# A change to a kernel

A Trainium2 kernel in raw Bass. Each change is traced through the code before it is run; then its result is given, and at the end why.

## The inputs

From the reference program:

~~~python
kernel_name = 'mk_conv_seq_d2_conv_nhwc512_r2_66afb5'
~~~

The reference program's inputs, by name, type and shape:

~~~text
x: float32 [2, 32, 32, 256]
L0_conv_gamma: float32 [256]
L0_conv_beta: float32 [256]
L0_conv_wq: float32 [256, 256]
L0_conv_bq: float32 [256]
L0_conv_wk: float32 [256, 256]
L0_conv_bk: float32 [256]
L0_conv_wv: float32 [256, 256]
L0_conv_bv: float32 [256]
L0_conv_wp: float32 [256, 256]
L0_conv_bp: float32 [256]
L1_conv_gn_gamma: float32 [256]
L1_conv_gn_beta: float32 [256]
L1_conv_wq: float32 [256, 256]
L1_conv_bq: float32 [256]
L1_conv_wk: float32 [256, 256]
L1_conv_bk: float32 [256]
L1_conv_wv: float32 [256, 256]
L1_conv_bv: float32 [256]
L1_conv_wo: float32 [256, 256]
L1_conv_bo: float32 [256]
~~~

## The kernel

This version passes the check below. Parts that the changes do not touch are left out, as marked.

~~~python
from contextlib import ExitStack
import concourse.bass as bass
from concourse import mybir
F32 = mybir.dt.float32
F32R = mybir.dt.float32r
ALU = mybir.AluOpType
ACT = mybir.ActivationFunctionType
AX_X = mybir.AxisListType.X
P = 128
GROUPS = 32
EPS = (1e-5, 1e-6)
BANK = 512
VECTORS = ("gamma", "beta", "bv", "bq", "bk", "bp")
WIDE = VECTORS[3:6]
def two_attention_layers(nc, x, layers, vectors, out):
    IMAGES, N, C = x.shape
    LAYERS = len(layers)
    UNITS = IMAGES * LAYERS
    KC = C // P
    NB = N // P
    HALVES = N // BANK
    CHUNKS = UNITS * HALVES
    QB = BANK // P
    SQ = 32
    BLOCKS = BANK // SQ
# ... lines 26 to 30 left out
    WX = C + 2
    VX = 2 * C + 2
    SCALE = C ** -0.5
    NV = len(VECTORS)
    NR = NB // 2
    TQ = KC * HALVES
    RING = 7
    TILES = 12
# ... lines 39 to 73 left out
    with ExitStack() as ctx:
        def sb(name, shape, dt=F32, stack=ctx):
            return stack.enter_context(nc.sbuf_tensor(name, shape, dt))
# ... lines 77 to 80 left out
        ident = sb("ident", [P, P])
# ... lines 82 to 85 left out
        A_hi = sb("A_hi", [P, LAYERS, KC, C], F32R)
        A_lo = sb("A_lo", [P, LAYERS, KC, C], F32R)
        Wx_hi = sb("Wx_hi", [P, LAYERS, KC, WX], F32R)
        Wx_lo = sb("Wx_lo", [P, LAYERS, KC, WX], F32R)
        U0, D0, NATT = 0, KC, KC + 1
        att = sb("att", [P, LAYERS, NATT])
        eps = sb("eps", [P, LAYERS])
        ones = sb("ones", [P, P], F32R)
        out_bias = sb("out_bias", [P, LAYERS, C])
        moved = sb("moved", [P, KC, NB, QUARTERS, SQ])
        xraw = sb("xraw", [P, KC, N])
        xn_hi = sb("xn_hi", [P, KC, N], F32R)
        xn_lo = sb("xn_lo", [P, KC, N], F32R)
        t_hi = sb("t_hi", [P, KC, N], F32R)
        t_lo = sb("t_lo", [P, KC, N], F32R)
        V = [sb(f"V{i}", [P, NB, VX], F32R) for i in range(2)]
        w_row = sb("w_row", [P, NB])
        R = sb("R", [P, BANK])
        neg_max = sb("neg_max", [P, QB])
        neg_less = sb("neg_less", [P, QB])
        neg_shift = sb("neg_shift", [P, QB])
        folded = sb("folded", [P, 2, BLOCKS])
        w_query = sb("w_query", [2 * SQ, HALVES, BLOCKS])
        spread = sb("spread", [P, BLOCKS])
        S = sb("S", [P, TILES, BANK])
# ... lines 111 to 127 stand in the diff
                     for l in range(LAYERS) for k in ("wq", "wk", "wv", "wp")}
            vec_rows = sb("vec_rows", [LAYERS * NV, C], stack=early)
            wide = sb("wide", [P, LAYERS, len(WIDE), C], stack=early)
            wqT = sb("wqT", [P, LAYERS, KC, C], stack=early)
            wkT_bk = sb("wkT_bk", [P, LAYERS, KC, C + 1], stack=early)
            wvT = sb("wvT", [P, LAYERS, KC, C], stack=early)
            products = sb("products", [P, LAYERS, NATT, C], stack=early)
            weighted = sb("weighted", [P, LAYERS, KC, C], stack=early)
            weighted_hi = sb("weighted_hi", [P, LAYERS, C], F32R, stack=early)
            weighted_lo = sb("weighted_lo", [P, LAYERS, C], F32R, stack=early)
        P_hi = sb("P_hi", [P, P_TILES, BANK], F32R)
        P_lo = sb("P_lo", [P, P_TILES, BANK], F32R)
        ring = [ps(f"ring{i}") for i in range(RING)]
        X = ps("X")
        def bank_of(*tile):
            return ring[ring_place[tile] % RING]
        ld_x = [[sem(f"ld_x{b}_{r}") for r in range(NR)] for b in range(IMAGES)]
        ld_w = {(l, k): sem(f"ld_{k}{l}") for l in range(LAYERS) for k in ("wq", "wk", "wv", "wp")}
        st_x = [[sem(f"st_x{b}_{r}") for r in range(NR)] for b in range(IMAGES)]
        mv_x = {(v, r): sem(f"mv_x{v}_{r}") for v in range(1, UNITS) for r in range(NR)}
        ld_vec = sem("ld_vec")
        ld_wide = [sem(f"ld_wide{l}") for l in range(LAYERS)]
# ... lines 150 to 158 left out
        pe_vec = sem("pe_vec")
        pe_wT = sem("pe_wT")
        pe_A = sem("pe_A")
        pe_Wx = sem("pe_Wx")
        pe_oa = sem("pe_oa")
        pe_xT = sem("pe_xT")
        pe_gm = sem("pe_gm")
        pe_gv = sem("pe_gv")
        pe_t = sem("pe_t")
# ... lines 168 to 174 left out
        ac_Wx = sem("ac_Wx")
        ac_xT = sem("ac_xT")
        ac_xn = sem("ac_xn")
        ac_xh = sem("ac_xh")
        ac_t = sem("ac_t")
# ... lines 180 to 184 left out
        dv_vec = sem("dv_vec")
        dv_A = sem("dv_A")
        dv_Wx = sem("dv_Wx")
        dv_ob = sem("dv_ob")
        dv_att = sem("dv_att")
        dv_turn = sem("dv_turn")
        dv_bn = sem("dv_bn")
        dv_stat = sem("dv_stat")
        dv_xn = sem("dv_xn")
        dv_xl = sem("dv_xl")
# ... lines 195 to 200 left out
        dv_shift = sem("dv_shift")
        dv_D = sem("dv_D")
        dv_inv = sem("dv_inv")
        dv_O = sem("dv_O")
        def mean_bank(v):
# ... lines 206 to 212 stand in the diff
        def wait_for_x_low(engine, v, quarters):
            if v < IMAGES:
                engine.wait_ge(dv_xl, v * TQ + quarters)
            else:
                engine.wait_ge(po_xl, (v - IMAGES) * TQ + quarters)
        block = ctx.enter_context(nc.Block())
        @block.sync
        def _(sp):
            def load_image(b):
                for r in range(NR):
                    sp.dma_start(xnat[:, b, 2 * r:2 * r + 2, :], x_rows[b, :, 2 * r:2 * r + 2, :]
                                 ).then_inc(ld_x[b][r], 16)
            def load_weights(l, names):
                for name in names:
                    sp.dma_start(w_raw[l, name][:], layers[l][name].rearrange("(k p) d -> p k d", p=P)
                                 ).then_inc(ld_w[l, name], 16)
            def load_wide(l):
# ... lines 230 to 241 stand in the diff
                pieces = source.rearrange("(t j) (k a c) -> k a j t c", j=SQ, k=KC, c=SQ)
                place = moved[:, :, :, :, :].rearrange("p k i g c -> p k (i g) c")
                tokens = slice(2 * QUARTERS * r, 2 * QUARTERS * (r + n))
                for k in range(KC):
                    for a in range(QUARTERS):
                        sp.dma_start(place[a * SQ:(a + 1) * SQ, k, tokens, :], pieces[k, a, :, tokens, :]
                                     ).then_inc(mv_x[v, r], 16)
            load_moved(1, 0, NR)
            load_image(1)
            for b in range(IMAGES):
                for r, n in ((0, 2), (2, 1), (3, 1)):
# ... lines 253 to 255 left out
                    sp.wait_ge(dv_turn, b * NR + r + n)
# ... lines 257 to 265 left out
        def _(pool):
            nc.gpsimd.memset(ident[:], 1.0).then_inc(po_const, 1)
# ... lines 268 to 279 left out
            def power(v):
                pool.wait_ge(dv_stat, v * STAT + VARE)
                nc.gpsimd.tensor_tensor(r0[:], var_e[:], minus_half[:], ALU.pow).then_inc(po_r0, 1)
            def weighted_rows(l):
                r = l * NV + VECTORS.index("bv")
                pool.wait_ge(ld_w[l, "wp"], 16)
                for k in range(KC):
                    nc.gpsimd.tensor_scalar(weighted[:, l, k, :], w_raw[l, "wp"][:, k, :], vec_cols[:, k, r:r + 1],
                                            None, ALU.mult).then_inc(po_bv, 1)
# ... lines 289 to 294 left out
                nc.gpsimd.tensor_tensor(weighted_lo[:, l, :], weighted[:, l, 0, :], weighted_hi[:, l, :].bitcast(F32),
                                        ALU.subtract).then_inc(po_bv, 1)
            def residual(u, i):
                if u == 0:
                    pool.wait_ge(pe_xT, i // 2 + 1)
# ... lines 300 to 304 left out
                nc.gpsimd.tensor_tensor(rows, rows, out_bias[:, u // IMAGES, :], ALU.add).then_inc(po_resid, 1)
            def p_low(c, kb):
                pool.wait_ge(ac_P, c * NB + kb + 1)
                nc.gpsimd.tensor_tensor(P_lo[:, exp_of(c, kb), :], S[:, tile_of(c, kb), :],
                                        P_hi[:, exp_of(c, kb), :].bitcast(F32), ALU.subtract).then_inc(po_P, 1)
# ... lines 310 to 323 left out
            def x_low(v, q):
                h, k = divmod(q, KC)
                cols = slice(h * BANK, (h + 1) * BANK)
                pool.wait_ge(ac_xh, v * TQ + q + 1)
                nc.gpsimd.tensor_tensor(xn_lo[:, k, cols], xraw[:, k, cols], xn_hi[:, k, cols].bitcast(F32),
                                        ALU.subtract).then_inc(po_xl, 1)
            pool.wait_ge(dv_const, 1)
            pool.wait_ge(dv_vec, 1)
            for l in range(LAYERS):
                nc.gpsimd.tensor_copy(wkT_bk[:, l, :, C], vec_cols[:, :, l * NV + VECTORS.index("bk")]
# ... lines 334 to 338 left out
            for u in range(UNITS):
# ... lines 340 to 346 left out
                if 0 < u < UNITS - 1:
                    power(u + 1)
                    for q in range(TQ):
                        x_low(u + 1, q)
                for kb in range(NB):
                    p_low(2 * u + 1, kb)
        @block.scalar
# ... lines 354 to 360 stand in the diff
                bank, dst = ((ring[4], wqT[:, l]), (ring[5], wkT_bk[:, l, :, 0:C]), (X, wvT[:, l]))[n]
                act.wait_ge(pe_wT, 3 * l + n + 1)
                nc.scalar.copy(dst, bank[:, :].rearrange("p (k c) -> p k c", k=KC)).then_inc(ac_wT, 1)
            def A_high(l, k):
                bank = ring[4 * l + k]
                act.wait_ge(pe_A, KC * l + k + 1)
                nc.scalar.activation(A_hi[:, l, k, :], bank[:, 0:C], ACT.Identity, scale=SCALE)
# ... lines 368 to 375 stand in the diff
                act.wait_ge(dv_stat, v * STAT + SHIFT)
                cols = slice(h * BANK, (h + 1) * BANK)
                nc.scalar.activation(xraw[:, k, cols], xraw[:, k, cols], ACT.Identity, bias=shift[:, k:k + 1],
# ... lines 379 to 411 stand in the diff
                                     bias=att[:, u // IMAGES, U0 + k:U0 + k + 1]).then_inc(ac_t, 1)
            def v_high(u, m):
                if u >= 2:
                    act.wait_ge(pe_O, 2 * (u - 1) * QB)
                act.wait_ge(pe_V, u * NB + m + 1)
                nc.scalar.copy(V[u % 2][:, m, 0:C], bank_of("V", u, m)[:, 0:C]).then_inc(ac_V, 1)
            def score_copy(c, kb):
# ... lines 419 to 421 left out
                nc.scalar.copy(S[:, tile_of(c, kb), :], bank_of("S", c, kb)[:]).then_inc(ac_S, 1)
            def exponentials(c, kb):
                if c > 1:
                    act.wait_ge(pe_O, (c - 1) * QB)
                act.wait_ge(dv_D, c * NB + kb + 1)
# ... lines 427 to 435 stand in the diff
                score_copy(0, kb)
            for m in range(NB):
                v_high(0, m)
            for kb in range(NB):
                score_copy(1, kb)
# ... lines 441 to 443 left out
            for q in range(TQ):
                normalise(1, q)
                if q:
                    xn_high(1, q - 1)
                if q == 2:
                    exponentials(1, 0)
            xn_high(1, TQ - 1)
            for kb in range(1, 6):
                if kb == 5:
                    t_high(1, 0, 0)
                exponentials(1, kb)
            t_high(1, 0, 1)
            for u in range(1, UNITS):
# ... lines 457 to 470 left out
                if more:
# ... lines 472 to 475 left out
                    xn_high(u + 1, TQ - 1)
                for kb in range(6):
                    if more and kb in (1, 2):
                        t_high(u + 1, 0, kb - 1)
# ... lines 480 to 488 left out
        def _(dve):
# ... lines 490 to 494 left out
            for l in range(LAYERS):
                nc.vector.memset(eps[:, l:l + 1], EPS[l])
                for wx in (Wx_hi, Wx_lo):
                    last = nc.vector.memset(wx[:, l, :, C + 1:WX].bitcast(F32), 0.0)
            last.then_inc(dv_const, 1)
# ... lines 500 to 509 stand in the diff
                                        ).then_inc(dv_turn, 1)
                    dve.wait_ge(dv_turn, (v - 1) * NR + r + 1)
                for k in range(KC):
                    last = nc.vector.bn_stats(bn[:, k, r, :], xraw[:, k, 2 * r * P:2 * (r + 1) * P])
                last.then_inc(dv_bn, 1)
            def A_low(l, k):
                bank = ring[4 * l + k]
                dve.wait_ge(ac_A, KC * l + k + 1)
                nc.vector.scalar_tensor_tensor(A_lo[:, l, k, :], bank[:, 0:C], SCALE,
                                               A_hi[:, l, k, :].bitcast(F32), ALU.mult, ALU.subtract)
                nc.vector.scalar_tensor_tensor(Wx_lo[:, l, k, C:C + 1], bank[:, C:C + 1], SCALE,
# ... lines 521 to 528 stand in the diff
                bq, bk = (wide[:, l, WIDE.index(name), :] for name in ("bq", "bk"))
                dve.wait_ge(ld_wide[l], 16)
                nc.vector.tensor_tensor_reduce(out=products[:, l, n, :], in0=w_raw[l, "wk"][:, n, :] if n < KC else bk,
                                               in1=bq, scale=SCALE, scalar=0.0, op0=ALU.mult, op1=ALU.add,
                                               accum_out=att[:, l, n:n + 1]).then_inc(dv_att, 1)
            def output_biases():
                dve.wait_ge(pe_oa, 1)
                for l in range(LAYERS):
                    dve.wait_ge(ld_wide[l], 16)
                    last = nc.vector.tensor_tensor(out_bias[:, l, :], ring[RING - 1][:, l * C:(l + 1) * C],
                                                   wide[:, l, WIDE.index("bp"), :], ALU.add)
                last.then_inc(dv_ob, 1)
            def channel_statistics(v):
                dve.wait_ge(dv_bn, v * NR + NR)
                for k in range(KC):
                    last = nc.vector.bn_aggr(mv[:, k, :], bn[:, k, :, :].rearrange("p b s -> p (b s)"))
                last.then_inc(dv_stat, 1)
# ... lines 546 to 558 stand in the diff
                                        ).then_inc(dv_stat, 1)
            def affine_map(v):
# ... lines 561 to 591 stand in the diff
            for r in range(NR):
# ... lines 593 to 610 stand in the diff
                dve.wait_ge(ac_t, u * TQ + h * KC + k + 1)
                cols = slice(h * BANK, (h + 1) * BANK)
                nc.vector.scalar_tensor_tensor(t_lo[:, k, cols], bank_of("t", u, h, k)[:],
                                               att[:, u // IMAGES, U0 + k:U0 + k + 1],
                                               t_hi[:, k, cols].bitcast(F32), ALU.add, ALU.subtract).then_inc(dv_t, 1)
            def v_low(u, m):
                bank = bank_of("V", u, m)
                dve.wait_ge(ac_V, u * NB + m + 1)
                nc.vector.tensor_tensor(V[u % 2][:, m, C + 2:VX], bank[:, 0:C], V[u % 2][:, m, 0:C].bitcast(F32),
                                        ALU.subtract)
                nc.vector.tensor_scalar(w_row[:, m:m + 1], bank[:, C:C + 1], att[:, u // IMAGES, D0:D0 + 1], None,
                                        ALU.add).then_inc(dv_V, 1)
            def running_max(c, kb):
# ... lines 624 to 626 left out
                earlier = R[:] if kb > 1 else S[:, tile_of(c, 0), :]
                nc.vector.tensor_tensor(R[:], bank_of("S", c, kb)[:], earlier, ALU.max).then_inc(dv_R, 1)
            def query_maxima(c):
                dve.wait_ge(pe_R, c + 1)
                nc.vector.tensor_reduce(neg_max[:], X[:, :].rearrange("p (j n) -> p j n", j=QB), AX_X, ALU.max,
                                        negate=True).then_inc(dv_max, 1)
            def query_shift(c):
                dve.wait_ge(dv_V, c // 2 * NB + (c % 2 + 1) * QB)
                w = w_row[:, (c % 2) * QB:(c % 2 + 1) * QB]
                dve.wait_ge(dv_max, c + 1)
                nc.vector.tensor_tensor(neg_less[:], neg_max[:], w, ALU.subtract).then_inc(dv_shift, 1)
                dve.wait_ge(dv_shift, 2 * c + 1)
                nc.vector.tensor_tensor(neg_shift[:], neg_less[:], w, ALU.add).then_inc(dv_shift, 1)
            def maxima_to_all(c, meanwhile=lambda: None):
                half, quarter, n = 2 * SQ, SQ, c - BY_PE
                dve.wait_ge(dv_R, count_R(c, NB - 1))
                nc.vector.transpose(X[:], R[:]).then_inc(dv_fold, 1)
# ... lines 644 to 648 left out
                at = [X[:, BLOCKS * m:BLOCKS * (m + 1)] for m in range(4)]
                nc.vector.tensor_copy(at[0][0:half], folded[half:P, 0, :]).then_inc(dv_fold, 1)
# ... lines 651 to 655 left out
                nc.vector.tensor_copy(at[1][quarter:half], folded[0:quarter, 1, :]).then_inc(dv_fold, 1)
# ... lines 657 to 662 left out
                nc.vector.tensor_tensor(at[3][0:half], at[2][0:half], w, ALU.subtract).then_inc(dv_fold, 1)
                dve.wait_ge(dv_fold, 7 * n + 7)
                nc.vector.tensor_tensor(spread[0:half, :], at[3][0:half], w, ALU.add)
                nc.vector.tensor_tensor(spread[half:P, :], at[3][0:half], w, ALU.add).then_inc(dv_X, 1)
                dve.wait_ge(dv_X, 2 * n + 1)
                nc.vector.transpose(X[:], spread[:, :, None].to_broadcast([P, BLOCKS, SQ])).then_inc(dv_X, 1)
            def shifted(c, kb):
# ... lines 670 to 673 left out
                tile = S[:, tile_of(c, kb), :]
                nc.vector.tensor_tensor(tile, X[:], tile, ALU.add).then_inc(dv_D, 1)
            def output(c, j):
                n, bank = c * QB + j, bank_of("O", c, j)
                inv = row_inv[:, n % 2:n % 2 + 1]
                dve.wait_ge(pe_O, n + 1)
                nc.vector.reciprocal(inv, bank[:, C:C + 1]).then_inc(dv_inv, 1)
                dve.wait_ge(po_resid, n + 1)
                dve.wait_ge(dv_inv, n + 1)
                rows = xnat[:, (c // 2) % IMAGES, (c % 2) * QB + j, :]
                nc.vector.scalar_tensor_tensor(rows, bank[:, 0:C], inv, rows, ALU.mult, ALU.add).then_inc(dv_O, 1)
# ... lines 685 to 707 stand in the diff
                if m == 2:
                    query_maxima(0)
            query_shift(0)
# ... lines 711 to 716 stand in the diff
            for kb in range(1, NB):
                running_max(1, kb)
                if kb < NB - 1:
                    shifted(0, kb + 1)
# ... lines 721 to 727 left out
            for q in range(2, TQ):
# ... lines 729 to 731 left out
            for j in range(QB):
                output(0, j)
                if j in (1, 3):
                    t_low(1, 0, j // 2)
            for u in range(1, UNITS):
# ... lines 737 to 783 left out
                if more:
# ... lines 785 to 789 left out
                    t_low(u + 1, 0, 0)
                    shifted(second, 5)
                    t_low(u + 1, 0, 1)
# ... lines 793 to 798 left out
            for j in range(QB):
                output(CHUNKS - 1, j)
        @block.tensor
        def _(pe):
            def transpose_weight(l, n):
                name, bank = (("wq", ring[4]), ("wk", ring[5]), ("wv", X))[n]
# ... lines 805 to 812 stand in the diff
                                                   w_raw[l, name][:, kc, kd * P:(kd + 1) * P], ident[:])
# ... lines 814 to 819 stand in the diff
                    last = nc.tensor.matmul(bank[:, 0:C + 1], wqT[:, l, kd, mc * P:(mc + 1) * P],
                                            wkT_bk[:, l, kd, :], start=(kd == 0), stop=(kd == KC - 1))
                last.then_inc(pe_A, 1)
# ... lines 823 to 829 stand in the diff
                last.then_inc(pe_Wx, 1)
            def output_biases_to_all():
                pe.wait_ge(po_bv, 5 * LAYERS)
                nc.tensor.matmul(ring[RING - 1][:], ones[:], weighted_hi[:, :, :].rearrange("p l c -> p (l c)"),
                                 start=True, stop=False)
                nc.tensor.matmul(ring[RING - 1][:], ones[:], weighted_lo[:, :, :].rearrange("p l c -> p (l c)"),
                                 start=False, stop=True).then_inc(pe_oa, 1)
            def transpose_rows(bank, r):
                for k in range(KC):
                    for i in range(2):
                        last = nc.tensor.transpose(bank[:, (2 * k + i) * P:(2 * k + i + 1) * P],
                                                   xnat[:, 0, 2 * r + i, k * P:(k + 1) * P], ident[:])
                last.then_inc(pe_xT, 1)
            def wait_for_bank(*tile):
                n = ring_place[tile] - RING
                if n < 0:
                    if tile[0] == "S":
                        pe.wait_ge(dv_A, LAYERS * KC)
# ... lines 848 to 850 left out
                kind, *at = ring_order[n]
                if kind == "t":
                    pe.wait_ge(dv_t, at[0] * TQ + at[1] * KC + at[2] + 1)
                elif kind == "M":
                    pe.wait_ge(dv_stat, at[0] * STAT + DEV)
                elif kind == "G":
                    pe.wait_ge(dv_stat, at[0] * STAT + VARE)
                elif kind == "V":
                    pe.wait_ge(dv_V, at[0] * NB + at[1] + 1)
                elif kind == "O":
                    pe.wait_ge(dv_O, at[0] * QB + at[1] + 1)
                elif at[1] == 0:
                    pe.wait_ge(ac_S, at[0] * NB + 1)
# ... lines 864 to 872 stand in the diff
            def variance_of_groups(v):
                if v:
                    wait_for_bank("G", v)
                pe.wait_ge(dv_stat, v * STAT + VARC)
                nc.tensor.matmul(variance_bank(v), group_mean[:], var_c[:], start=True, stop=True).then_inc(pe_gv, 1)
            def keep_running(n):
                for _ in range(n):
                    nc.tensor.matmul(ring[RING - 1][:, 0:P], R[:, 0:P], R[:, 0:P], start=True, stop=True)
# ... lines 881 to 924 stand in the diff
                    nc.tensor.matmul(bank[:], A_lo[:, l, kc, mine], xn_hi[:, kc, cols], start=(kc == 0), stop=False)
                    nc.tensor.matmul(bank[:], A_hi[:, l, kc, mine], xn_lo[:, kc, cols], start=False, stop=False)
                    last = nc.tensor.matmul(bank[:], A_hi[:, l, kc, mine], xn_hi[:, kc, cols],
                                            start=False, stop=(kc == KC - 1))
                last.then_inc(pe_t, 1)
            def values(u, m):
                l = u // IMAGES
                wait_for_bank("V", u, m)
                wait_for_x_low(pe, u, (m // QB + 1) * KC)
                bank = bank_of("V", u, m)[:, 0:WX]
                rows = slice(m * P, (m + 1) * P)
                for kc in range(KC):
                    nc.tensor.matmul(bank, xn_lo[:, kc, rows], Wx_hi[:, l, kc, :], start=(kc == 0), stop=False)
                    nc.tensor.matmul(bank, xn_hi[:, kc, rows], Wx_lo[:, l, kc, :], start=False, stop=False)
                    last = nc.tensor.matmul(bank, xn_hi[:, kc, rows], Wx_hi[:, l, kc, :],
                                            start=False, stop=(kc == KC - 1))
                last.then_inc(pe_V, 1)
            def scores(c, kb):
                u, h = divmod(c, 2)
                pe.wait_ge(dv_t, u * TQ + (h + 1) * KC)
                wait_for_bank("S", c, kb)
                bank = bank_of("S", c, kb)
                keys = slice(kb * P, (kb + 1) * P)
                cols = slice(h * BANK, (h + 1) * BANK)
                for kc in range(KC):
                    nc.tensor.matmul(bank[:], xn_lo[:, kc, keys], t_hi[:, kc, cols], start=(kc == 0), stop=False)
                    nc.tensor.matmul(bank[:], xn_hi[:, kc, keys], t_lo[:, kc, cols], start=False, stop=False)
                    last = nc.tensor.matmul(bank[:], xn_hi[:, kc, keys], t_hi[:, kc, cols],
                                            start=False, stop=(kc == KC - 1))
                last.then_inc(pe_S, 1)
            def maxima_by_query(c):
# ... lines 956 to 958 left out
                else:
                    pe.wait_ge(dv_Wx, LAYERS * KC)
                for j in range(QB):
                    last = nc.tensor.transpose(X[:, j * P:(j + 1) * P], R[:, j * P:(j + 1) * P], ident[:])
                last.then_inc(pe_R, 1)
            def shift_to_all(c):
                pe.wait_ge(dv_shift, 2 * c + 2)
                for j in range(QB):
                    last = nc.tensor.transpose(X[:, j * P:(j + 1) * P], neg_shift[:, j:j + 1].to_broadcast([P, P]),
                                               ident[:])
                last.then_inc(pe_M, 1)
            def attend(c, j, kb):
                v, tile, mine = V[(c // 2) % 2], exp_of(c, kb), slice(j * P, (j + 1) * P)
                bank = bank_of("O", c, j)
                nc.tensor.matmul(bank[:, 0:C + 2], P_hi[:, tile, mine], v[:, kb, 0:C + 2], start=(kb == 0), stop=False)
                nc.tensor.matmul(bank[:, 0:C], P_hi[:, tile, mine], v[:, kb, C + 2:VX], start=False, stop=False)
                last = nc.tensor.matmul(bank[:, 0:C + 2], P_lo[:, tile, mine], v[:, kb, 0:C + 2],
                                        start=False, stop=(kb == NB - 1))
                if kb == NB - 1:
                    last.then_inc(pe_O, 1)
            def attention(c, behind, statistics=False):
                pe.wait_ge(po_P, (c + 1) * NB)
                for j in range(QB):
                    wait_for_bank("O", c, j)
                    for kb in range(NB):
                        attend(c, j, kb)
                        if statistics and (j, kb) == (0, 6):
                            mean_of_groups(c // 2 + 1)
# ... lines 987 to 990 left out
            def attention_by_keys(c, kb):
                pe.wait_ge(po_P, c * NB + kb + 1)
                for j in range(QB):
                    if kb == 0:
                        wait_for_bank("O", c, j)
# ... lines 996 to 1003 stand in the diff
            for m in range(NB):
                values(0, m)
                if m == 0:
                    mean_of_groups(1)
# ... lines 1008 to 1067 left out
~~~

## The check

Each version is built for the chip and then run in the instruction-level simulator with its race detector on. The run must end, and the outputs must be finite and agree with the reference within bounds. A version can fail by a data race, a semaphore race, a deadlock, NaN or inf, wrong values, a read of memory that it has not written, or a refusal by the build. The simulator fills memory that was never written with NaN and refuses most reads of bytes that still belong to an earlier tile. The race detector takes semaphore waits and drains, with what follows from them, as order. Queue order serves between TensorE's matmuls and transposes, except in the row-tile case below; on another engine it does not order a compute instruction's write after an earlier compute instruction's read, whatever the distance. It also counts as data races, when nothing orders them, two engines on one PSUM bank and 32-partition quadrant, reads included; two matmuls from different row tiles of one tiling mode into one bank and quadrant; and two Pool instructions in which different Q7 cores both read or both write the same 16 partitions, the cores being counted from each operand's start partition. A wait on an engine's compute instruction covers its earlier compute instructions. Most reads of SBUF or PSUM bytes last written under another tensor's name are refused, padding included.

## Change 1, to the kernel above

~~~diff
--- before.py
+++ after.py
@@ -111,17 +111,15 @@
         row_inv = sb("row_inv", [P, 2])
         bn = sb("bn", [P, KC, NR, 6])
         mv = sb("mv", [P, KC, 2])
-        gmean = sb("gmean", [P, KC])
+        less_mean = sb("less_mean", [P, KC])
         dev = sb("dev", [P, KC])
-        dev2 = sb("dev2", [P, KC])
         var_c = sb("var_c", [P, KC])
         var_e = sb("var_e", [P, KC])
         r0 = sb("r0", [P, KC])
         r0sq = sb("r0sq", [P, KC])
-        r_err = sb("r_err", [P, KC])
-        rstd = sb("rstd", [P, KC])
+        factor = sb("factor", [P, KC])
+        r0_gamma = sb("r0_gamma", [P, KC])
         gain = sb("gain", [P, KC])
-        gain_mean = sb("gain_mean", [P, KC])
         shift = sb("shift", [P, KC])
         with ExitStack() as early:
             w_raw = {(l, k): sb(f"w_{k}{l}", [P, KC, C], stack=early)
@@ -206,7 +204,7 @@
             return ring[RING - 1][:, C:C + KC] if v == 0 else bank_of("M", v)[:, 0:KC]
         def variance_bank(v):
             return ring[RING - 1][:, C:C + KC] if v == 0 else bank_of("G", v)[:, 0:KC]
-        AGGR, DEV, DEV2, VARC, VARE, R0SQ, RERR, RSTD, GAIN, GMUL, SHIFT = range(1, 12)
+        AGGR, DEV, VARC, VARE, R0SQ, FACTOR, GAIN, SHIFT = range(1, 9)
         STAT = SHIFT
         def count_R(c, kb):
             return c * (NB - 1) + kb
@@ -230,12 +228,10 @@
                 at = VECTORS.index(WIDE[0])
                 sp.dma_start(wide[:, l], vectors_of_layer[:, l, at:at + len(WIDE), :].to_broadcast([P, len(WIDE), C])
                              ).then_inc(ld_wide[l], 16)
-            load_weights(0, ("wq", "wk"))
             load_image(0)
-            load_weights(0, ("wv", "wp"))
-            load_weights(1, ("wq", "wk"))
+            load_weights(0, ("wq", "wk", "wv", "wp"))
             load_wide(0)
-            load_weights(1, ("wv", "wp"))
+            load_weights(1, ("wq", "wk", "wv", "wp"))
             load_wide(1)
             def load_moved(v, r, n=1):
                 source = x[v] if v < IMAGES else between[v - IMAGES]
@@ -354,7 +350,7 @@
         def _(act):
             act.dma_start(vec_rows[:], vectors).then_inc(ld_vec, 16)
             def raw_rows(r, bank):
-                act.wait_ge(pe_xT, r + 1)
+                act.wait_ge(dv_bn, r + 1)
                 nc.scalar.copy(xraw[:, :, 2 * r * P:2 * (r + 1) * P], bank[:, :].rearrange("p (k n) -> p k n", k=KC)
                                ).then_inc(ac_xT, 1)
             def weight_transposed(l, n):
@@ -368,8 +364,8 @@
                 nc.scalar.activation(Wx_hi[:, l, k, C:C + 1], bank[:, C:C + 1], ACT.Identity, scale=SCALE
                                      ).then_inc(ac_A, 1)
             def Wx_high(l, k):
-                bank = ring[2 + k][:, 0:C] if l == 0 else X[:, k * C:(k + 1) * C]
-                act.wait_ge(pe_Wx, KC * l + (k + 1 if l == 0 else KC))
+                bank = X[:, k * C:(k + 1) * C]
+                act.wait_ge(pe_Wx, KC * (l + 1))
                 nc.scalar.copy(Wx_hi[:, l, k, 0:C], bank).then_inc(ac_Wx, 1)
             def normalise(v, q):
                 h, k = divmod(q, KC)
@@ -379,33 +375,24 @@
                                      scale=gain[:, k:k + 1]).then_inc(ac_xn, 1)
             def xn_high(v, q):
                 h, k = divmod(q, KC)
+                cols = slice(h * BANK, (h + 1) * BANK)
                 if v:
                     act.wait_ge(pe_S, v * 2 * NB)
-                if v:
                     act.wait_ge(ac_xn, (v - 1) * TQ + q + 1)
+                    nc.scalar.copy(xn_hi[:, k, cols], xraw[:, k, cols]).then_inc(ac_xh, 1)
                 else:
-                    act.wait_ge(dv_xn, q + 1)
-                cols = slice(h * BANK, (h + 1) * BANK)
-                nc.scalar.copy(xn_hi[:, k, cols], xraw[:, k, cols]).then_inc(ac_xh, 1)
+                    act.wait_ge(dv_stat, SHIFT)
+                    nc.scalar.activation(xn_hi[:, k, cols], xraw[:, k, cols], ACT.Identity, bias=shift[:, k:k + 1],
+                                         scale=gain[:, k:k + 1]).then_inc(ac_xh, 1)
+            for r in range(NR):
+                raw_rows(r, ring[r])
             weight_transposed(0, 0)
             weight_transposed(0, 1)
-            for r in range(NR):
-                raw_rows(r, ring[2 + r % 2])
-                if r == 2:
-                    A_high(0, 0)
+            weight_transposed(0, 2)
+            A_high(0, 0)
             A_high(0, 1)
-            weight_transposed(0, 2)
-            weight_transposed(1, 0)
-            weight_transposed(1, 1)
-            Wx_high(0, 0)
-            Wx_high(0, 1)
-            weight_transposed(1, 2)
-            xn_high(0, 0)
-            xn_high(0, 1)
-            for k in range(KC):
-                A_high(1, k)
-            xn_high(0, 2)
-            xn_high(0, 3)
+            for q in range(TQ):
+                xn_high(0, q)
             def t_high(u, h, k):
                 act.wait_ge(pe_t, u * TQ + h * KC + k + 1)
                 nc.scalar.activation(t_hi[:, k, h * BANK:(h + 1) * BANK], bank_of("t", u, h, k)[:], ACT.Identity,
@@ -427,9 +414,17 @@
                 tile = tile_of(c, kb)
                 nc.scalar.activation(P_hi[:, exp_of(c, kb), :], S[:, tile, :], ACT.Exp)
                 nc.scalar.activation(S[:, tile, :], S[:, tile, :], ACT.Exp).then_inc(ac_P, 1)
-            for h in range(HALVES):
-                for k in range(KC):
-                    t_high(0, h, k)
+            for k in range(KC):
+                t_high(0, 0, k)
+            for k in range(KC):
+                Wx_high(0, k)
+            for n in range(2):
+                weight_transposed(1, n)
+            for k in range(KC):
+                t_high(0, 1, k)
+            weight_transposed(1, 2)
+            for k in range(KC):
+                A_high(1, k)
             for k in range(KC):
                 Wx_high(1, k)
             for kb in range(NB):
@@ -500,10 +495,13 @@
             dve.wait_ge(dv_const, 1)
             def statistics_of(v, r):
                 if v == 0:
-                    dve.wait_ge(ac_xT, r + 1)
+                    dve.wait_ge(pe_xT, r + 1)
+                    for k in range(KC):
+                        last = nc.vector.bn_stats(bn[:, k, r, :], ring[r][:, 2 * k * P:2 * (k + 1) * P])
+                    last.then_inc(dv_bn, 1)
+                    return
                 else:
-                    if v > 1:
-                        wait_for_x_low(dve, v - 1, TQ)
+                    wait_for_x_low(dve, v - 1, TQ)
                     dve.wait_ge(mv_x[v, 0 if v == 1 or r == 1 else r], MOVED)
                     nc.vector.transpose(xraw[:, :, 2 * r * P:2 * (r + 1) * P],
                                         moved[:, :, 2 * r:2 * r + 2].rearrange("p k i g c -> p k (i g c)")
@@ -521,8 +519,8 @@
                                                Wx_hi[:, l, k, C:C + 1].bitcast(F32), ALU.mult, ALU.subtract
                                                ).then_inc(dv_A, 1)
             def Wx_low(l, k):
-                bank = ring[2 + k][:, 0:C] if l == 0 else X[:, k * C:(k + 1) * C]
-                dve.wait_ge(ac_Wx, KC * l + (k + 1 if l == 0 else KC))
+                bank = X[:, k * C:(k + 1) * C]
+                dve.wait_ge(ac_Wx, KC * (l + 1))
                 nc.vector.tensor_tensor(Wx_lo[:, l, k, 0:C], bank, Wx_hi[:, l, k, 0:C].bitcast(F32), ALU.subtract
                                         ).then_inc(dv_Wx, 1)
             def attention_vector(l, n):
@@ -546,13 +544,14 @@
             def group_deviation(v):
                 at = v * STAT
                 dve.wait_ge(pe_gm, v + 1)
-                nc.vector.tensor_copy(gmean[:], mean_bank(v))
                 dve.wait_ge(dv_stat, at + AGGR)
                 nc.vector.tensor_tensor(dev[:], mv[:, :, 0], mean_bank(v), ALU.subtract).then_inc(dv_stat, 1)
+                nc.vector.tensor_scalar(less_mean[:], mean_bank(v), -1.0, None, ALU.mult)
                 dve.wait_ge(dv_stat, at + DEV)
-                nc.vector.tensor_tensor(dev2[:], dev[:], dev[:], ALU.mult).then_inc(dv_stat, 1)
-                dve.wait_ge(dv_stat, at + DEV2)
-                nc.vector.tensor_tensor(var_c[:], dev2[:], mv[:, :, 1], ALU.add).then_inc(dv_stat, 1)
+                for k in range(KC):
+                    last = nc.vector.scalar_tensor_tensor(var_c[:, k:k + 1], dev[:, k:k + 1], dev[:, k:k + 1],
+                                                          mv[:, k, 1:2], ALU.mult, ALU.add)
+                last.then_inc(dv_stat, 1)
             def variance(v):
                 dve.wait_ge(pe_gv, v + 1)
                 nc.vector.tensor_scalar(var_e[:], variance_bank(v), eps[:, v // IMAGES:v // IMAGES + 1], None, ALU.add
@@ -561,31 +560,35 @@
                 at = v * STAT
                 gamma, beta = (vec_cols[:, :, (v // IMAGES) * NV + n] for n in range(2))
                 dve.wait_ge(po_r0, v + 1)
-                nc.vector.tensor_tensor(r0sq[:], r0[:], r0[:], ALU.mult).then_inc(dv_stat, 1)
+                for k in range(KC):
+                    last = nc.vector.scalar_tensor_tensor(r0sq[:, k:k + 1], r0[:, k:k + 1], r0[:, k:k + 1],
+                                                          var_e[:, k:k + 1], ALU.mult, ALU.mult)
+                last.then_inc(dv_stat, 1)
+                nc.vector.tensor_tensor(r0_gamma[:], r0[:], gamma, ALU.mult)
                 dve.wait_ge(dv_stat, at + R0SQ)
-                nc.vector.scalar_tensor_tensor(r_err[:], r0sq[:], -0.5, var_e[:], ALU.mult, ALU.mult
-                                               ).then_inc(dv_stat, 1)
-                dve.wait_ge(dv_stat, at + RERR)
-                nc.vector.scalar_tensor_tensor(rstd[:], r_err[:], 1.5, r0[:], ALU.add, ALU.mult).then_inc(dv_stat, 1)
-                dve.wait_ge(dv_stat, at + RSTD)
-                nc.vector.tensor_tensor(gain[:], rstd[:], gamma, ALU.mult).then_inc(dv_stat, 1)
+                nc.vector.tensor_scalar(factor[:], r0sq[:], -0.5, 1.5, ALU.mult, ALU.add).then_inc(dv_stat, 1)
+                dve.wait_ge(dv_stat, at + FACTOR)
+                nc.vector.tensor_tensor(gain[:], factor[:], r0_gamma[:], ALU.mult).then_inc(dv_stat, 1)
                 dve.wait_ge(dv_stat, at + GAIN)
-                nc.vector.tensor_tensor(gain_mean[:], gain[:], gmean[:], ALU.mult).then_inc(dv_stat, 1)
-                dve.wait_ge(dv_stat, at + GMUL)
-                nc.vector.tensor_tensor(shift[:], beta, gain_mean[:], ALU.subtract).then_inc(dv_stat, 1)
-            def normalise(v, quarters=range(TQ)):
-                dve.wait_ge(dv_stat, v * STAT + SHIFT)
-                for q in quarters:
-                    h, k = divmod(q, KC)
-                    cols = slice(h * BANK, (h + 1) * BANK)
-                    nc.vector.tensor_scalar(xraw[:, k, cols], xraw[:, k, cols], gain[:, k:k + 1], shift[:, k:k + 1],
-                                            ALU.mult, ALU.add).then_inc(dv_xn, 1)
+                for k in range(KC):
+                    last = nc.vector.scalar_tensor_tensor(shift[:, k:k + 1], less_mean[:, k:k + 1], gain[:, k:k + 1],
+                                                          beta[:, k:k + 1], ALU.mult, ALU.add)
+                last.then_inc(dv_stat, 1)
+            def normalise_first(q):
+                h, k = divmod(q, KC)
+                dve.wait_ge(ac_xT, 2 * (h + 1))
+                dve.wait_ge(dv_stat, SHIFT)
+                nc.vector.tensor_scalar(S[:, q, :], xraw[:, k, h * BANK:(h + 1) * BANK], gain[:, k:k + 1],
+                                        shift[:, k:k + 1], ALU.mult, ALU.add).then_inc(dv_xn, 1)
             def xn_low(v, q):
                 h, k = divmod(q, KC)
                 cols = slice(h * BANK, (h + 1) * BANK)
+                if v == 0:
+                    dve.wait_ge(dv_xn, q + 1)
                 dve.wait_ge(ac_xh, v * TQ + q + 1)
-                nc.vector.tensor_tensor(xn_lo[:, k, cols], xraw[:, k, cols], xn_hi[:, k, cols].bitcast(F32),
-                                        ALU.subtract).then_inc(dv_xl, 1)
+                normal = xraw[:, k, cols] if v else S[:, q, :]
+                nc.vector.tensor_tensor(xn_lo[:, k, cols], normal, xn_hi[:, k, cols].bitcast(F32), ALU.subtract
+                                        ).then_inc(dv_xl, 1)
             dve.wait_ge(pe_vec, 1)
             nc.vector.tensor_copy(vec_cols[:], X[:, 0:KC * LAYERS * NV].rearrange("p (k r) -> p k r", k=KC)
                                   ).then_inc(dv_vec, 1)
@@ -593,18 +596,18 @@
                 statistics_of(0, r)
             channel_statistics(0)
             group_deviation(0)
+            variance(0)
+            attention_vector(0, 0)
+            affine_map(0)
+            for q in range(2):
+                normalise_first(q)
             A_low(0, 0)
-            variance(0)
             A_low(0, 1)
-            affine_map(0)
-            normalise(0, range(0, 2))
-            Wx_low(0, 0)
             xn_low(0, 0)
             xn_low(0, 1)
-            attention_vector(0, 0)
             attention_vector(0, 1)
-            normalise(0, range(2, 4))
-            Wx_low(0, 1)
+            normalise_first(2)
+            normalise_first(3)
             xn_low(0, 2)
             xn_low(0, 3)
             def t_low(u, h, k):
@@ -685,23 +688,22 @@
             for k in range(KC):
                 t_low(0, 0, k)
             for k in range(KC):
+                Wx_low(0, k)
+            for k in range(KC):
+                t_low(0, 1, k)
+            statistics_of(1, 0)
+            for k in range(KC):
                 A_low(1, k)
+            statistics_of(1, 1)
+            for k in range(KC):
+                Wx_low(1, k)
+            output_biases()
+            statistics_of(1, 2)
+            statistics_of(1, 3)
+            channel_statistics(1)
             attention_vector(0, 2)
-            for k in range(KC):
-                t_low(0, 1, k)
-            output_biases()
-            for k in range(KC):
-                Wx_low(1, k)
-            statistics_of(1, 0)
             for kb in range(1, NB):
                 running_max(0, kb)
-                if kb >= NR:
-                    if kb > NR:
-                        attention_vector(1, kb - NR - 1)
-                else:
-                    statistics_of(1, kb)
-                if kb == NR:
-                    channel_statistics(1)
             group_deviation(1)
             for m in range(QB):
                 v_low(0, m)
@@ -711,6 +713,8 @@
             variance(1)
             for m in range(QB, NB):
                 v_low(0, m)
+                if m < NB - 1:
+                    attention_vector(1, m - QB)
             shifted(0, 0)
             affine_map(1)
             shifted(0, 1)
@@ -805,8 +809,11 @@
                 pe.wait_ge(ld_w[l, name], 16)
                 if l:
                     pe.wait_ge(ac_wT, n + 1)
-                elif name == "wv":
-                    pe.wait_ge(dv_vec, 1)
+                if name == "wv":
+                    if l:
+                        pe.wait_ge(dv_Wx, KC)
+                    else:
+                        pe.wait_ge(dv_vec, 1)
                 for kd in range(KC):
                     for kc in range(KC):
                         last = nc.tensor.transpose(bank[:, kd * C + kc * P:kd * C + (kc + 1) * P],
@@ -814,6 +821,8 @@
                 last.then_inc(pe_wT, 1)
             def A_product(l, mc):
                 bank = ring[4 * l + mc]
+                if l == 0:
+                    pe.wait_ge(ac_xT, mc + 1)
                 pe.wait_ge(ac_wT, 3 * l + 2)
                 pe.wait_ge(po_bk, l + 1)
                 for kd in range(KC):
@@ -823,7 +832,7 @@
             def Wx_product(l, mc):
                 pe.wait_ge(ac_wT, 3 * l + 3)
                 pe.wait_ge(ld_w[l, "wp"], 16)
-                bank = ring[2 + mc][:, 0:C] if l == 0 else X[:, mc * C:(mc + 1) * C]
+                bank = X[:, mc * C:(mc + 1) * C]
                 for kd in range(KC):
                     last = nc.tensor.matmul(bank, wvT[:, l, kd, mc * P:(mc + 1) * P],
                                             w_raw[l, "wp"][:, kd, :], start=(kd == 0), stop=(kd == KC - 1))
@@ -864,9 +873,7 @@
                 else:
                     pe.wait_ge(dv_R, count_R(*at))
             def mean_of_groups(v):
-                if v == 0:
-                    pe.wait_ge(ac_xT, NR)
-                else:
+                if v:
                     wait_for_bank("M", v)
                 pe.wait_ge(dv_stat, v * STAT + AGGR)
                 nc.tensor.matmul(mean_bank(v), group_mean[:], mv[:, :, 0], start=True, stop=True).then_inc(pe_gm, 1)
@@ -881,44 +888,45 @@
             pe.wait_ge(dv_ones, 1)
             keep_running(6)
             pe.wait_ge(po_const, 5)
-            transpose_weight(0, 0)
-            pe.wait_ge(ld_vec, 16)
-            for k in range(KC):
-                last = nc.tensor.transpose(X[:, k * LAYERS * NV:(k + 1) * LAYERS * NV],
-                                           vec_rows[:, k * P:(k + 1) * P], ident[0:LAYERS * NV, 0:LAYERS * NV])
-            last.then_inc(pe_vec, 1)
-            transpose_weight(0, 1)
             for r in range(NR):
                 pe.wait_ge(ld_x[0][r], 16)
-                if r >= 2:
-                    pe.wait_ge(ac_xT, r - 1)
-                transpose_rows(ring[2 + r % 2], r)
+                transpose_rows(ring[r], r)
                 if r == 0:
-                    A_product(0, 0)
-            A_product(0, 1)
+                    pe.wait_ge(ld_vec, 16)
+                    for k in range(KC):
+                        last = nc.tensor.transpose(X[:, k * LAYERS * NV:(k + 1) * LAYERS * NV],
+                                                   vec_rows[:, k * P:(k + 1) * P],
+                                                   ident[0:LAYERS * NV, 0:LAYERS * NV])
+                    last.then_inc(pe_vec, 1)
+            transpose_weight(0, 0)
+            transpose_weight(0, 1)
+            mean_of_groups(0)
             transpose_weight(0, 2)
-            mean_of_groups(0)
-            transpose_weight(1, 0)
-            transpose_weight(1, 1)
             variance_of_groups(0)
             for mc in range(KC):
-                Wx_product(0, mc)
-            transpose_weight(1, 2)
-            for mc in range(KC):
-                A_product(1, mc)
-            for mc in range(KC):
-                Wx_product(1, mc)
+                A_product(0, mc)
             def t_product(u, h, k):
                 l = u // IMAGES
                 if u == 0:
                     if h == 0:
                         pe.wait_ge(dv_A, KC)
                     else:
-                        pe.wait_ge(dv_Wx, KC)
+                        pe.wait_ge(ac_xT, NR)
                 wait_for_bank("t", u, h, k)
                 bank = bank_of("t", u, h, k)
                 cols = slice(h * BANK, (h + 1) * BANK)
                 mine = slice(k * P, (k + 1) * P)
+                if u == 0 and k == 0:
+                    for kc in range(KC):
+                        pe.wait_ge(ac_xh, h * KC + kc + 1)
+                        nc.tensor.matmul(bank[:], A_lo[:, l, kc, mine], xn_hi[:, kc, cols], start=(kc == 0), stop=False)
+                        nc.tensor.matmul(bank[:], A_hi[:, l, kc, mine], xn_hi[:, kc, cols], start=False, stop=False)
+                    for kc in range(KC):
+                        wait_for_x_low(pe, u, h * KC + kc + 1)
+                        last = nc.tensor.matmul(bank[:], A_hi[:, l, kc, mine], xn_lo[:, kc, cols],
+                                                start=False, stop=(kc == KC - 1))
+                    last.then_inc(pe_t, 1)
+                    return
                 for kc in range(KC):
                     if k == 0:
                         wait_for_x_low(pe, u, h * KC + kc + 1)
@@ -996,8 +1004,17 @@
                     attend(c, j, kb)
             for k in range(KC):
                 t_product(0, 0, k)
+            for mc in range(KC):
+                Wx_product(0, mc)
+            transpose_weight(1, 0)
+            transpose_weight(1, 1)
             for k in range(KC):
                 t_product(0, 1, k)
+            transpose_weight(1, 2)
+            for mc in range(KC):
+                A_product(1, mc)
+            for mc in range(KC):
+                Wx_product(1, mc)
             output_biases_to_all()
             for kb in range(NB):
                 scores(0, kb)
~~~

### Trace

**Step 1. Hunks in order.** Sizes: KC=2, NR=4, NB=8, TQ=4, C=256, QB=4, NATT=3.
- Buffers: `gmean`, `dev2`, `r_err`, `rstd`, `gain_mean` go; `less_mean`, `factor`, `r0_gamma` come, all [P,2].
- Stat constants: STAT falls from 11 to 8.
- Sync: load order only.
- Scalar: `raw_rows` waits on `dv_bn`; `Wx_high` reads only X; `xn_high` for v=0 normalises directly from `xraw`; the early sequence is reordered.
- Vector: `statistics_of(0, r)` reads `ring[r]`; `Wx_low` reads X; statistics chain rewritten; `normalise_first` writes S[:,0..3]; the early sequence and the `attention_vector` calls move.
- Tensor: image transposes go to ring[0..3]; Wx goes to X; waits in `A_product`, `transpose_weight`, `mean_of_groups` and `t_product` change; order changes.

**Step 2. Image transposes.** PE writes ring[r] and increments `pe_xT`. DVE waits `pe_xT, r + 1`, reads columns 256k..256k+255 (matching `(2*k+i)*P`) and increments `dv_bn`. ACT waits `dv_bn, r + 1` before reading the same bank. For r=0, 1 and 3 the bank passes PE, DVE, ACT with no overlap. `A_product(0, mc)` reuses ring[0] and ring[1] after `ac_xT, mc + 1`, which follows the DVE read too. The first-half t tiles wait `dv_A, 2`; the second-half ones wait `ac_xT, 4`, which frees ring[2] and ring[3]. The assignment of t tiles to these banks is left out, but these waits cover the earlier readers of ring[0..3].

**Step 3. X.** Vector columns, wv transpose, Wx(0), wv transpose of layer 1 and Wx(1) follow one another there. The waits are `dv_vec, 1`; `ac_wT, 3`; `dv_Wx, 2`; `ac_wT, 6`. `Wx_low(0, k)` waits `ac_Wx, 2`, so both ACT reads end before the DVE reads of that bank. Layer 1 waits `pe_Wx, 4` and `ac_Wx, 4`. `transpose_weight(1, 2)` needs `dv_Wx` 2, and DVE reaches `Wx_low(0, k)` without needing that transpose. No cycle or collision.

**Step 4. Statistics.** Increments: AGGR 1, DEV 2, VARC 3, VARE 4, R0SQ 5, FACTOR 6, GAIN 7, SHIFT 8, matching STAT=8. Algebra: var_c = dev·dev + var; r0sq = r0·r0·var_e; factor = 1.5 − 0.5·r0sq; gain = factor·r0·gamma; shift = −mean·gain + beta. All are equivalent to the old form. `r0_gamma` carries no increment, but the later FACTOR increment is waited on and covers it; GAIN covers `less_mean`. Operands are [P,1] or [P,2], with at most one PSUM input.

**Step 5. `less_mean` reads the mean bank after DEV is incremented.** Can the next user of an M bank, released by `at[0] * STAT + DEV`, collide with that read? For v=0 the next writer waits VARC, which is later. For v=1, if the ring follows the printed order, M(1) stands directly after V(0,0). The tile seven places after V(0,0) waits `dv_V` 1, from `v_low(0, 0)`, which DVE issues after all of `group_deviation(1)`. PE meets that wait before the one on M. For v>=2 the ring order and the schedule are left out, so this stays undecided there.

**Step 6. `xraw` on ACT.** `xn_high(0, q)` reads bytes ACT wrote in `raw_rows`; is that ordered now that `mean_of_groups(0)` lost its `ac_xT` wait? SHIFT alone does not give it. `A_high(0, 0)`, earlier on ACT, waits `pe_A, 1`; that product waited `ac_wT, 2`, issued after all four `raw_rows`. That chain closes it.

**Step 7. S as scratch.** `normalise_first` waits `ac_xT` 2 or 4 and SHIFT; `xn_low` waits `dv_xn, q + 1`. The first `score_copy` depends on scores, which wait `dv_t` 2, after all four `xn_low` on DVE. No stale read or early overwrite.

**Step 8. The early stack.** `attention_vector(1, m - QB)` runs at m=4, 5, 6, giving n=0, 1, 2. It precedes `shifted(0, 0)`, and `exponentials(0, 0)` waits `dv_D, 1` before writing `P_hi`. The reused space is therefore ordered.

**Step 9. `att` for unit 0.** `t_high(0, h, k)` reads `att[:, u // IMAGES, U0 + k:U0 + k + 1]` on ACT as its bias. DVE writes it in `attention_vector(0, k)` and increments `dv_att`. The printed `t_high` waits only `pe_t, u * TQ + h * KC + k + 1`. What orders the write first?

The new DVE order is: `variance(0)`, `attention_vector(0, 0)`, `affine_map(0)`, `normalise_first` 0 and 1, `A_low` 0 and 1, `xn_low(0, 0)`, `xn_low(0, 1)`, `attention_vector(0, 1)`, `normalise_first(2)` and so on.

Trip k=0: column 0 is written before SHIFT, and ACT waited `dv_stat, SHIFT` in `xn_high`. Ordered.

Trip k=1: column 1 is written after `xn_low(0, 1)`. ACT waits `pe_t, 2`. On PE, `t_product(0, 0, 0)` waits `dv_A, 2`, `ac_xh` 1 and 2, and `dv_xl` 1 and 2. All of these lie before `attention_vector(0, 1)` on DVE or on ACT. `t_product(0, 0, 1)` waits `dv_A, 2` again; its `wait_for_x_low` stands under `if k == 0:` and is skipped. Its increment brings `pe_t` to 2, with nothing from DVE later than `dv_xl` 2.

ACT's own earlier waits could supply the edge. They are `dv_bn` up to 4, `pe_wT` up to 3, `pe_A` up to 2, SHIFT four times and `pe_t` 1. None follows `attention_vector(0, 1)`. The removed code had `act.wait_ge(dv_xn, q + 1)` in `xn_high`; its q=2 and q=3 trips required `normalise(0, range(2, 4))`, issued after both attention vectors. That edge went with the wait.

**Step 10. Could another path restore it?** `wait_for_bank` has left-out lines in its `n < 0` branch; the printed part there adds a wait for `S` tiles only. No printed line supplies a later DVE wait for this t tile. The second-half products do wait `dv_xl` 3, but they come after `pe_t` 2 and do not protect this ACT read. DVE's own later read is ordered: `xn_low(0, 2)` waits `dv_xn, 3`, which follows the write. Only the ACT read at h=0, k=1 is exposed. The Trainium skill's architecture page says that engines run in parallel and synchronise only through semaphores, so the likely earlier finish of the reduction is no order.

**Step 11. Weighing.** The waits for t, Wx and the first transposes form no cycle, and no formula differs. The M-bank read in Step 5 is closed for unit 1 and undecided later. The definite gap in the printed lines is the DVE write of `att[:, 0, 1]` through `accum_out` against ACT's bias read in `t_high(0, 0, 1)`. It comes early and is unordered on every schedule, even if simulated timing leaves the value right. The forecast is a report of a data race on `att`.

Verdict before the run: it fails with a data race (chance of passing: 7 in 100).

### Result

The version failed with a data race.

~~~text
RaceCondition: Single-core race (core 0)
READ(att) without proper synchronization with prior op WRITE(att) which is DVE instruction #45, but this READ is only synchronized with DVE instructions through #44.
Prior Instruction I-1243 : DVE TENSOR_TENSOR_REDUCE wait:S[ld_wide0]>=16 out=[dt.float32@products_set+256:[[1536, 128], [1, 256]], dt.float32@att_set+1:[[6, 128], [1, 1]]] in=[dt.float32@w_wk0_set+256:[[512, 128], [1, 256]], dt.float32@wide_set:[[1536, 128], [1, 256]], 0, 0.0625] isa_opcode=174 verify=True op_name=TENSOR_TENSOR_REDUCE rd1_en=True subdim=0 shape=CustomDveShape.TTSS imm2=0.0 row=1 perf_max=0 stateful=False 
Current Instruction I-562 : ACT Activation wait:S[pe_t]>=2 out=[dt.float32r@t_hi_set+1024:[[2048, 128], [1, 512]]] in=[dt.float32@ring1_set:[[512, 128], [1, 512]], dt.float32@att_set+1:[[6, 128], [1, 1]], 1, 0] func=ActivationFunctionType.Identity  update:S[ac_t]++1
~~~

## Trying a fix

Step 9 found it: I-1243 is `attention_vector(0, 1)`, DVE #45; I-562 is `t_high(0, 0, 1)`, covered only through #44. ACT must wait for `dv_att`, which keeps the new DVE order. Step 5's late `less_mean` bank read, after DEV's increment, is moved before it.

~~~diff
--- before.py
+++ after.py
@@ -396,4 +396,6 @@
             def t_high(u, h, k):
                 act.wait_ge(pe_t, u * TQ + h * KC + k + 1)
+                if u == 0:
+                    act.wait_ge(dv_att, k + 1)
                 nc.scalar.activation(t_hi[:, k, h * BANK:(h + 1) * BANK], bank_of("t", u, h, k)[:], ACT.Identity,
                                      bias=att[:, u // IMAGES, U0 + k:U0 + k + 1]).then_inc(ac_t, 1)
@@ -546,6 +548,6 @@
                 dve.wait_ge(pe_gm, v + 1)
                 dve.wait_ge(dv_stat, at + AGGR)
+                nc.vector.tensor_scalar(less_mean[:], mean_bank(v), -1.0, None, ALU.mult)
                 nc.vector.tensor_tensor(dev[:], mv[:, :, 0], mean_bank(v), ALU.subtract).then_inc(dv_stat, 1)
-                nc.vector.tensor_scalar(less_mean[:], mean_bank(v), -1.0, None, ALU.mult)
                 dve.wait_ge(dv_stat, at + DEV)
                 for k in range(KC):
~~~

The first two `dv_att` increments belong to columns 0 and 1, so `k + 1` orders each ACT bias read. Neither attention vector needs `t_high`, so no cycle arises, and later increments follow the counted ones on DVE. With `less_mean` first, DEV covers both reads of the mean bank; the AGGR wait still orders its rewrite after the previous `shift`. The remaining risk is a fault hidden in left-out ring or schedule lines, which seems small. Chance of passing: 84 in 100.

The patched version passed the check.

The run confirms that the version with both hunks passes; it was not run on a chip. The `dv_att` wait cures the fault. It gives up any overlap of `t_high(0, 0, 1)` with `attention_vector(0, 1)`, and repeats for the second half, where the order already stands. Issuing that vector before `xn_low(0, 1)` would also serve, through `dv_xl` 2. The `less_mean` swap was not tested alone, so its need is not proven.

## Why change 1 failed

The deciding rule is in the check and in the Trainium skill's architecture page: engines order each other only through semaphores, and unsynchronised access is a real hazard. A chip could read the bias too early; whether its timing would lose is not run.

Before change 1, the third and fourth trips of `xn_high` supplied the order, by waiting for normalisation issued after both attention vectors.

The trace in hindsight. The forecast was right, by the real cause. Step 9 decided it and holds: the message confirms the column, the read and the missing edge; the removed `dv_xn` wait is read from the diff. Step 5 rests on an assumed ring order and stays undecided for v>=2; the patched version moves that `less_mean` read, so its pass does not settle whether the old place was a fault. Step 10 rests in part on left-out lines of `wait_for_bank`, and the message settles that those add no later DVE edge for this tile.

To carry over. When a reordering removes a cross-engine wait, list every later read or write that the wait also ordered, on that engine or on one that waits on it, including small bias operands whose own semaphore is not waited on, and check each against the new issue order of the other engine's accesses to the same bytes.
